# A change to a kernel

A Trainium2 kernel in raw Bass. Each change is traced through the code before it is run; then its result is given, and at the end why.

## The inputs

From the reference program:

~~~python
kernel_name = 'mk_xattn_ffn_d1_seqx_r4_77ce2e'
~~~

The reference program's inputs, by name, type and shape:

~~~text
x: float32 [16, 128, 512]
ctx_1024: float32 [16, 128, 256]
L0_xattn_Wq: float32 [512, 512]
L0_xattn_bq: float32 [512]
L0_xattn_Wk: float32 [256, 512]
L0_xattn_bk: float32 [512]
L0_xattn_Wv: float32 [256, 512]
L0_xattn_bv: float32 [512]
L0_xattn_Wkv_dca: float32 [256, 1024]
L0_xattn_bkv_dca: float32 [1024]
L0_xattn_qn_w: float32 [32]
L0_xattn_qn_b: float32 [32]
L0_xattn_kn_w: float32 [32]
L0_xattn_kn_b: float32 [32]
L0_xattn_kn_dca_w: float32 [32]
L0_xattn_kn_dca_b: float32 [32]
L0_xattn_Wo: float32 [512, 512]
L0_xattn_bo: float32 [512]
L0_ffn_kernel: float32 [512, 512]
L0_ffn_bias: float32 [512]
~~~

## The kernel

This version passes the check below. Parts that the changes do not touch are left out, as marked.

~~~python
from contextlib import ExitStack
import numpy as np
import concourse.bass as bass
from concourse import mybir
FP32 = mybir.dt.float32
FP32R = mybir.dt.float32r
FP16 = mybir.dt.float16
BF16 = mybir.dt.bfloat16
I32 = mybir.dt.int32
ALU = mybir.AluOpType
ACT = mybir.ActivationFunctionType
AX = mybir.AxisListType
class Batch:
    def __init__(self, const, reg=None):
        self.const, self.reg = const, reg
        self.parity = const % 2
    def back(self, n):
        return Batch(self.const - n, self.reg)
    def has(self, n):
# ... lines 20 to 25 stand in the diff
        if self.reg is None:
            return n * self.const + k
        return self.reg * (2 * n) + (n * self.const + k)
class Signal:
    def __init__(self, sem, per_batch=1, step=1):
        self.sem, self.n, self.step = sem, per_batch, step
    def of(self, batch, k=None):
        k = self.n if k is None else k
        return self.sem, batch.scaled(self.n * self.step, k * self.step)
class ParitySignal:
    def __init__(self, sems, step=16):
        self.sems, self.step = sems, step
    def sem(self, batch):
        return self.sems[batch.parity]
    def of(self, batch):
        return self.sems[batch.parity], self.step * (batch.const // 2 + 1)
def xattn_ffn(nc, x, ctx, Wq, bq, Wk, bk, Wv, bv, Wkv_dca, bkv_dca, qn_w, qn_b, kn_w, kn_b,
              kn_dca_w, kn_dca_b, Wo, bo, ffn_kernel, ffn_bias, out, dca_scratch, stack_scratch):
    B, T, D = x.shape
    CD = ctx.shape[2]
    DCA = 16
    MAIN = ctx.shape[1] - DCA
    H = 16
    HD = D // H
    P = 128
    XC, YC = D // P, CD // P
    G = 4
    HG = H // G
    VW = 2 * HD + 2
# ... lines 55 to 60 left out
    with ExitStack() as stack:
        def sb(name, shape, dt=FP32):
            return stack.enter_context(nc.sbuf_tensor(name, shape, dt))
        def signal(name, per_batch=1, step=1):
            return Signal(stack.enter_context(nc.semaphore(name)), per_batch, step)
        def parity_signal(name, step=16):
# ... lines 67 to 73 stand in the diff
        wo_raw = sb("wo_raw", [P, XC, D])
        wd_raw = sb("wd_raw", [P, YC, 2, D])
        wq_hi, wq_lo = sb("wq_hi", [P, XC, D], FP32R), sb("wq_lo", [P, XC, D], FP32R)
        wk_hi, wk_lo = sb("wk_hi", [P, YC, D], FP32R), sb("wk_lo", [P, YC, D], FP32R)
        wv_hi, wv_lo = sb("wv_hi", [P, YC, D], FP32R), sb("wv_lo", [P, YC, D], FP32R)
        wo_hi, wo_lo = sb("wo_hi", [P, XC, D], FP32R), sb("wo_lo", [P, XC, D], FP32R)
        head_mean = sb("head_mean", [P, 4, XC, H])
        prob_store = sb("prob_store", [P, 2, D])
        bias_heads, bias_mean = sb("bias_heads", [3 * H, HD]), sb("bias_mean", [3 * H, 1])
# ... lines 83 to 88 stand in the diff
        bound = sb("bound", [P, 2])
        top = sb("top", [P, 4])
        pow2 = sb("pow2", [P, 2], I32)
        pow2_inv = sb("pow2_inv", [P, 2])
        exp_scale = sb("exp_scale", [P, 1])
        sel = sb("sel", [P, H, P], BF16)
        bv_rows = sb("bv_rows", [8, P])
# ... lines 96 to 102 stand in the diff
        fk_scale = sb("fk_scale", [P, D])
        fb_row = sb("fb_row", [P, D])
        fb_stat = sb("fb_stat", [P, 4])
        minus_round = sb("minus_round", [P, 1])
        y_dca = sb("y_dca", [P, 2, CD])
        y_dcaT = sb("y_dcaT", [P, 2, YC, P])
        kv_dca = sb("kv_dca", [P, 2, 2, D])
        dca_ss, dca_small = sb("dca_ss", [P, 2, H]), sb("dca_small", [P, 6, 2, H])
        kdca_hi, kdca_lo = sb("kdca_hi", [P, XC, 2 * P], FP16), sb("kdca_lo", [P, XC, 2 * P], FP16)
# ... lines 112 to 114 left out
        xT_hi, xT_lo = sb("xT_hi", [P, XC, P], FP32R), sb("xT_lo", [P, XC, P], FP32R)
        yT_hi, yT_lo = sb("yT_hi", [P, YC, P], FP32R), sb("yT_lo", [P, YC, P], FP32R)
# ... lines 117 to 119 left out
        q_sq, k_sq, q_n, k_n = (spent[1][:, i] for i in range(4))
# ... lines 121 to 128 left out
        x_plus = y_dca[:].rearrange("p j n -> p (j n)")
        x_res = (y_dcaT[:].rearrange("p j c n -> p (j c n)"), sb("x_res", [P, D])[:])
        q_raw = sb("q_raw", [P, 2, D])
        probs = prob_store[:].rearrange("p a (h n) -> p a h n", n=P)
        k_raw = sb("k_raw", [P, 2, D])
        v_aug = sb("v_aug", [P, 2, H, VW])
        qk_ss, qk_small = sb("qk_ss", [P, 2, H]), sb("qk_small", [P, 6, 2, H])
        q_hi, q_lo = sb("q_hi", [P, XC, P], FP16), sb("q_lo", [P, XC, P], FP16)
        k_hi, k_lo = sb("k_hi", [P, XC, P], FP16), sb("k_lo", [P, XC, P], FP16)
        q_stack = sb("q_stack", [P, 2, HG, XC, P], FP16)
        k_stack = sb("k_stack", [P, 2, HG, XC, P], FP16)
# ... lines 140 to 144 left out
        cT_hi, cT_lo = sb("cT_hi", [P, XC, P], FP32R), sb("cT_lo", [P, XC, P], FP32R)
# ... lines 146 to 150 left out
        biases_in, norms_in, bv_in, bo_in = (signal(n) for n in ("biases_in", "norms_in", "bv_in", "bo_in"))
        fk_in, fb_in, dca_stored = signal("fk_in"), signal("fb_in"), signal("dca_stored")
        pool_steps, dve_steps = signal("pool_steps"), signal("dve_steps")
        bias_parted = signal("bias_parted")
        idents_made, tiles_made, sel_made = signal("idents_made"), signal("tiles_made"), signal("sel_made")
        ydcaT_ready, ydcaT_copied = signal("ydcaT_ready"), signal("ydcaT_copied")
# ... lines 157 to 160 left out
        wklo_ready, wqlo_ready, wvlo_ready, wolo_ready = (
            signal(n) for n in ("wklo_ready", "wqlo_ready", "wvlo_ready", "wolo_ready"))
        bias_split_ready, affine_ready = signal("bias_split_ready"), signal("affine_ready")
# ... lines 164 to 169 left out
        outb_ready, out_bias_ready = signal("outb_ready"), signal("out_bias_ready")
# ... lines 171 to 174 left out
        xres_loaded = parity_signal("xres_loaded")
# ... lines 176 to 180 left out
        xn_ready, xplus_ready = signal("xn_ready"), signal("xplus_ready")
# ... lines 182 to 185 left out
        kraw_ready, qraw_ready, vaug_ready = signal("kraw_ready"), signal("qraw_ready"), signal("vaug_ready")
        ksq_ready, qsq_ready = signal("ksq_ready"), signal("qsq_ready")
        kss_ready, qss_ready = signal("kss_ready"), signal("qss_ready")
# ... lines 189 to 206 left out
        attn_ready, x1_ready = signal("attn_ready"), signal("x1_ready")
        ln2_steps = signal("ln2_steps", 8)
        fcent_ready, frnd_ready, fint_ready = signal("fcent_ready"), signal("frnd_ready"), signal("fint_ready")
        fT_ready, fintT_ready, ffn_ready = signal("fT_ready"), signal("fintT_ready"), signal("ffn_ready")
        z_ready, zs_ready = signal("z_ready"), signal("zs_ready")
# ... lines 212 to 217 stand in the diff
        def key_heads(n):
            return wkv_raw[:, n].rearrange("p c (h s d) -> p c h s d", s=2, d=HD)[:, :, :, 0]
        def value_heads(n):
            return wkv_raw[:, n].rearrange("p c (h s d) -> p c h s d", s=2, d=HD)[:, :, :, 1]
        def stages(t, reg=None):
            found = []
            for ahead in (3, 2, 1, 0, -1, -2):
                c = t + ahead
                found.append(Batch(c, reg) if reg is not None or 0 <= c < B else None)
            return found
        def run(engine, step, setup=None):
# ... lines 229 to 234 left out
        def _(sp):
            def load(into, dst, src):
                sp.dma_start(dst, src).then_inc(into.sem, 16)
            def row(v, n=P):
                return v.rearrange("(a n) -> a n", a=1).to_broadcast([n, v.shape[0]])
# ... lines 240 to 245 left out
            for i in range(2):
                load(wkv_in, wkv_raw[:, i], chunked((Wk, Wv)[i]))
            load(wq_in, wq_raw[:], chunked(Wq))
            tokens(1)
            load(wo_in, wo_raw[:], chunked(Wo))
            load(fk_in, fk_raw[:], chunked(ffn_kernel))
            sp.wait_ge(tiles_made.sem, 8)
            sp.wait_ge(bias_parted.sem, 1)
            for part in range(3):
# ... lines 255 to 261 stand in the diff
            def flat(t):
                return t.rearrange("p c n -> p (c n)")
            def store(E):
                sp.wait_ge(*result_ready.of(E))
                sp.dma_start(out[E.index()], result).then_inc(stored.sem, 16)
            def step(L, A, N, Bt, C, D):
                if L is not None and L.has(2):
                    prev = L.back(2)
                    sp.wait_ge(*xn_ready.of(prev))
                    sp.dma_start(x_in[:, L.parity], x[L.index()]).then_inc(x_loaded.sem(L), 16)
                    sp.wait_ge(*yT_ready.of(prev))
                    sp.dma_start(y_in[:, L.parity], ctx[L.index()]).then_inc(y_loaded.sem(L), 16)
                if N is not None:
                    put = stack_scratch[N.parity]
                    pair = put.rearrange("w s (d g) n -> w (s d) (g n)", g=HG)
                    k_to, q_to = rows(k_stack[:, N.parity]), rows(q_stack[:, N.parity])
# ... lines 278 to 292 left out
                    for copy in range(2):
                        sp.dma_start(k_to[2 * HD * copy:2 * HD * (copy + 1)], pair[0]).then_inc(kstack_in.sem(N), 16)
# ... lines 295 to 301 left out
                    if N.has(2):
                        sp.wait_ge(*xplus_ready.of(N.back(2)))
                    sp.dma_start(x_res[N.parity], x[N.index()]).then_inc(xres_loaded.sem(N), 16)
# ... lines 305 to 310 left out
                    sp.dma_start(v_aug[MAIN:P, N.parity, :, HD:2 * HD],
# ... lines 312 to 315 left out
            sp.wait_ge(tiles_made.sem, 8)
            run(sp, step)
            store(Batch(B - 1))
            sp.wait_ge(stored.sem, 16 * B)
# ... lines 320 to 340 stand in the diff
            g.memset(max_parts[:], 0.0).then_inc(tiles_made.sem, 1)
            g.memset(minus_half[:], -0.5).then_inc(tiles_made.sem, 1)
            g.memset(qk_ss[:], 1.0).then_inc(tiles_made.sem, 1)
            def blocks(t):
# ... lines 345 to 351 stand in the diff
                        pool.wait_ge(sel_made.sem, 2)
                    for seg, lo, hi in ((0, 0, MAIN), (1, MAIN, P)):
                        part = sel[:, :, lo:hi]
                        g.affine_select(out=part, in_=part, compare_op=ALU.not_equal, fill=1.0, base=-seg - r0,
# ... lines 356 to 359 left out
            def low_values():
                pool.wait_ge(wvhi_ready.sem, 2)
                for n in range(2):
                    g.tensor_tensor(value_half(wv_lo[:], n), value_heads(n), value_half(wv_hi[:].bitcast(FP32), n),
                                    ALU.subtract).then_inc(wvlo_ready.sem, 1)
            def step(L, A, N, Bt, C, D):
                def centred():
                    if C is not None:
# ... lines 368 to 376 left out
                        g.tensor_scalar(f_cent, x1[:, C.const % 4], f_small[:, 0:1], 1.0, ALU.add, ALU.mult
# ... lines 378 to 385 left out
                def dca_columns():
# ... lines 387 to 389 left out
                    g.tensor_copy(k_hi[:, :, MAIN:P], kdca_hi[:, :, cols]).then_inc(dcacols_ready.sem, 1)
                    g.tensor_copy(k_lo[:, :, MAIN:P], kdca_lo[:, :, cols]).then_inc(dcacols_ready.sem, 1)
                def combine(gr):
# ... lines 393 to 395 left out
                    g.tensor_tensor(ctx_out[:, HG * gr:HG * (gr + 1)], seg_out[:, gr % 2, :, 0], seg_out[:, gr % 2, :, 1],
                                    ALU.add).then_inc(ctx_ready.sem, 1)
# ... lines 398 to 404 left out
                if N is not None:
# ... lines 406 to 416 left out
                    low(k_lo, k_n, k_hi, kn_ready, khi_ready, k_put, klo_ready, MAIN)
                centred()
                if D is not None:
# ... lines 420 to 422 left out
                    g.tensor_scalar(f_yr, f_y, f_small[:, 13:14], ROUND, ALU.mult, ALU.add
                                    ).then_inc(yrnd_ready.sem, 1)
                if C is not None:
                    pool.wait_ge(*ln2_steps.of(C, 7))
                    if C.has(1):
# ... lines 428 to 440 stand in the diff
                    combine(1)
                if L is not None:
                    p = L.parity
                    if L.first():
# ... lines 445 to 449 left out
                        pool.wait_ge(*xT_ready.of(L.back(2)))
                    pool.wait_ge(*ln1_rstd.of(L))
                    g.tensor_scalar(x_norm[:, p], x_in[:, p], x_small[:, 0:1], x_small[:, 2:3], ALU.add, ALU.mult
                                    ).then_inc(xn_ready.sem, 1)
# ... lines 454 to 459 stand in the diff
            s = nc.scalar
            def copy(dst, src):
                return s.activation(dst, src, ACT.Copy)
            def load(into, dst, src):
                act.dma_start(dst, src).then_inc(into.sem, 16)
            def k_half(b):
                return b.rearrange("(h s d) -> h s d", s=2, d=HD)[:, 0]
            load(biases_in, bias_heads[0:H], bq.rearrange("(h d) -> h d", d=HD))
            load(biases_in, bias_heads[H:H + H // 2], k_half(bk))
            load(biases_in, bias_heads[H + H // 2:2 * H], k_half(bv))
            load(biases_in, bias_heads[2 * H:3 * H], bkv_dca[0:D].rearrange("(h d) -> h d", d=HD))
            for n, w in enumerate((qn_w, qn_b, kn_w, kn_b, kn_dca_w, kn_dca_b)):
                load(norms_in, norm_w[:, n], w.rearrange("(a n) -> a n", a=1).to_broadcast([P, HD]))
            for j in range(2):
                load(dca_in, y_dca[:, j], ctx[8 * j:8 * (j + 1), MAIN:, :])
            load(wd_in, wd_raw[:].rearrange("p c s n -> p c (s n)"), Wkv_dca.rearrange("(c p) n -> p c n", p=P))
            for n, b in enumerate((bk, bv)):
                load(bv_in, bv_rows[2 * n:2 * n + 2].rearrange("c (h d) -> c h d", d=HD),
                     b.rearrange("(c h s d) -> c h s d", c=2, s=2, d=HD)[:, :, 1])
            load(bv_in, bv_rows[4:8, :], bkv_dca[D:2 * D].rearrange("(c n) -> c n", n=P))
            s.preload_act_table_set("natural_log_exp_and_others")
            def setup_keys():
                for n in range(2):
                    act.wait_ge(wkv_centred.sem, n + 1)
                    copy(value_half(wk_hi[:], n), key_heads(n)).then_inc(wkhi_ready.sem, 1)
            def setup_transposed():
                act.wait_ge(ydcaT_ready.sem, 1)
                copy(y_dcaT[:].rearrange("p j c n -> p (j c n)"), bank[7][:, :]).then_inc(ydcaT_copied.sem, 1)
            def setup_weights():
                for half in range(2):
                    act.wait_ge(wq_centred.sem, half + 1)
                    part = slice(XC // 2 * half, XC // 2 * (half + 1))
                    copy(wq_hi[:, part], wq_raw[:, part]).then_inc(wqhi_ready.sem, 1)
                for n in range(2):
                    act.wait_ge(wkv_in.sem, 16 * 2)
                    copy(value_half(wv_hi[:], n), value_heads(n)).then_inc(wvhi_ready.sem, 1)
            def setup_squares():
                for j in range(2):
                    act.wait_ge(kvdca_ready.sem, j + 1)
                    copy(kv_dca[:, j, 0], bank[4 + j][:, :]).then_inc(kvdca_copied.sem, 1)
                act.wait_ge(kvdca_copied.sem, 2)
                s.activation(dca_sq[:], kv_dca[:, :, 0], ACT.Square).then_inc(dcasq_ready.sem, 1)
            def setup_values():
                for j in range(2):
                    act.wait_ge(kvdca_ready.sem, j + 3)
                    copy(kv_dca[:, j, 1], bank[7 - j][:, :]).then_inc(kvdca_copied.sem, 1)
# ... lines 506 to 510 left out
            def setup_wo():
                act.wait_ge(wo_in.sem, 16)
                copy(wo_hi[:], wo_raw[:]).then_inc(wohi_ready.sem, 1)
            def setup_dca():
                act.wait_ge(affine_ready.sem, 2)
                for j in range(2):
                    act.wait_ge(dcaT_ready.sem, j + 1)
                    src = bank[4 + j][:, :]
                    s.activation(dca_n[:, j], src, ACT.Identity, bias=affine[:, 5:6], scale=affine[:, 4:5]
                                 ).then_inc(dcan_ready.sem, 1)
                    s.activation(kdca_hi[:, :, P * j:P * (j + 1)], src.rearrange("p (c n) -> p c n", n=P), ACT.Identity,
                                 bias=affine[:, 5:6], scale=affine[:, 4:5]).then_inc(dcahi_ready.sem, 1)
            def setup_ffn():
                act.wait_ge(fwide_ready.sem, 1)
                copy(fk_scale[:], bank[6][:, :]).then_inc(fkscale_ready.sem, 1)
                copy(fk_inv[:], bank[7][:, :]).then_inc(fkscale_ready.sem, 1)
            def step(L, A, N, Bt, C, D):
# ... lines 528 to 544 left out
                def normed(T_ready, bk, keys, first_col, n, n_ready, lo_done):
# ... lines 546 to 552 left out
                    s.activation(n.rearrange("p (c n) -> p c n", n=P)[:, :, 0:keys], src, ACT.Identity, bias=shift,
                                 scale=gain).then_inc(n_ready.sem, 1)
                def high(hi, n, n_ready, keys, put, done):
# ... lines 556 to 558 left out
                    copy(hi[:, :, 0:keys], n.rearrange("p (c n) -> p c n", n=P)[:, :, 0:keys]).then_inc(done.sem, 1)
                if N is not None:
# ... lines 561 to 564 left out
                    copy(v_aug[0:MAIN, N.parity, :, 0:HD],
                         bank[3][0:MAIN, :].rearrange("p (h d) -> p h d", d=HD)).then_inc(vaug_ready.sem, 1)
                if A is not None:
# ... lines 568 to 570 left out
                    copy(flat(yT_hi[:]), bank[1][:, 0:CD]).then_inc(yhi_ready.sem, 1)
# ... lines 572 to 576 left out
                    copy(flat(xT_hi[:]), bank[0][:, :]).then_inc(xhi_ready.sem, 1)
                    if A.first():
                        setup_weights()
                if N is not None:
                    if N.first():
                        setup_dca()
                    normed(kT_ready, 6, MAIN, 2, k_n, kn_ready, klo_ready)
                    normed(qT_ready, 2, P, 0, q_n, qn_ready, qlo_ready)
                    high(k_hi, k_n, kn_ready, MAIN, k_put, khi_ready)
                if Bt is not None:
# ... lines 587 to 589 left out
                    copy(maxT[:], bank[1][:, :].bitcast(BF16)[:, 0:P]).then_inc(maxT_ready.sem, 1)
# ... lines 591 to 593 left out
                        setup_wo()
                if A is not None:
                    act.wait_ge(*k_ready.of(A))
                    if A.has(2):
# ... lines 598 to 603 stand in the diff
                    expo(1)
                if A is not None:
                    act.wait_ge(*q_ready.of(A))
                    if A.has(2):
                        act.wait_ge(*qt_ready.of(A.back(2)))
# ... lines 609 to 622 stand in the diff
                    act.wait_ge(*frnd_ready.of(C))
                    if C.has(1):
                        act.wait_ge(*fT_ready.of(C.back(1)))
# ... lines 626 to 638 stand in the diff
                if N is not None and N.first():
                    setup_ffn()
                if D is not None:
                    act.wait_ge(*yrnd_ready.of(D))
                    if D.has(1):
                        act.wait_ge(*result_ready.of(D.back(1)))
                    s.activation(f_u, f_yr, ACT.Relu, bias=minus_round[:, 0:1]).then_inc(u_ready.sem, 1)
# ... lines 646 to 651 left out
                if Bt is not None:
# ... lines 653 to 655 left out
                    copy(flat(cT_hi[:]), bank[6][:, :]).then_inc(chi_ready.sem, 1)
            run(act, step, {-2: setup_keys, -1: setup_heads})
        @block.vector
        def _(dve):
# ... lines 660 to 673 left out
            def centre(heads, means, done, parts=1):
                link(v.tensor_reduce(means, heads, AX.X, ALU.add))
# ... lines 676 to 682 left out
            def low_keys(n):
                dve.wait_ge(wkhi_ready.sem, n + 1)
                v.tensor_tensor(value_half(wk_lo[:], n), key_heads(n), value_half(wk_hi[:].bitcast(FP32), n),
                                ALU.subtract).then_inc(wklo_ready.sem, 1)
            def low_queries():
                for half in range(2):
                    dve.wait_ge(wqhi_ready.sem, half + 1)
                    part = slice(XC // 2 * half, XC // 2 * (half + 1))
                    v.tensor_tensor(wq_lo[:, part], wq_raw[:, part], wq_hi[:, part].bitcast(FP32), ALU.subtract
                                    ).then_inc(wqlo_ready.sem, 1)
            def low_output():
                dve.wait_ge(wohi_ready.sem, 1)
                v.tensor_tensor(wo_lo[:], wo_raw[:], wo_hi[:].bitcast(FP32), ALU.subtract).then_inc(wolo_ready.sem, 1)
            def setup_biases():
                dve.wait_ge(biases_in.sem, 64)
                link(v.tensor_reduce(bias_mean[:], bias_heads[:], AX.X, ALU.add))
                link(v.tensor_scalar(bias_mean[:], bias_mean[:], 1.0 / HD, None, ALU.mult))
                link(v.tensor_scalar(bias_heads[:], bias_heads[:], bias_mean[:, 0:1], None, ALU.subtract))
                for part in range(3):
                    cast = v.tensor_copy(bias_parts[:, part], bias_heads[:])
                    if part < 2:
                        link(cast)
                        link(v.tensor_tensor(bias_heads[:], bias_heads[:], bias_parts[:, part], ALU.subtract))
                    else:
                        cast.then_inc(bias_parted.sem, 1)
            def setup_norms():
                dve.wait_ge(norms_in.sem, 16 * 6)
                for n in range(3):
                    link(v.tensor_reduce(bound[:, 0:2], norm_w[:, 2 * n:2 * n + 2], AX.X, ALU.max,
                                         apply_absolute_value=True))
                    link(v.scalar_tensor_tensor(top[:, n:n + 1], bound[:, 0:1], float(HD) ** 0.5, bound[:, 1:2],
                                                ALU.mult, ALU.add))
# ... lines 715 to 720 left out
            def setup_keys():
                setup_biases()
                dve.wait_ge(wkv_in.sem, 16 * 2)
                for n in range(2):
                    centre(key_heads(n), head_mean[:, 1 + n, 0:YC, 0:H // 2], wkv_centred)
                for n in range(2):
                    low_keys(n)
            def setup_queries():
                dve.wait_ge(wd_in.sem, 16)
                centre(wd_raw[:, :, 0].rearrange("p c (h d) -> p c h d", d=HD), head_mean[:, 0, 0:YC], wd_centred)
# ... lines 731 to 734 left out
            def setup_squares():
                dve.wait_ge(dcasq_ready.sem, 1)
                link(v.tensor_reduce(dca_ss[:], dca_sq[:].rearrange("p j (h d) -> p j h d", d=HD), AX.X, ALU.add))
                v.tensor_scalar(dca_small[:, 0], dca_ss[:], 1.0 / HD, HEAD_EPS, ALU.mult, ALU.add
                                ).then_inc(dcass_ready.sem, 1)
            def setup_affine():
# ... lines 741 to 746 left out
                v.tensor_tensor(bv_sum[:], bv_cols[:, 0:XC], bv_cols[:, XC:2 * XC], ALU.add
# ... lines 748 to 761 left out
                dve.wait_ge(fkT_ready.sem, 1)
                link(v.tensor_reduce(fk_cols[:, 0], bank[7][:, :].rearrange("p (c n) -> p c n", n=P), AX.X, ALU.max))
                link(v.tensor_scalar(fk_cols[:, 0], fk_cols[:, 0], TINY, 1.0 / QMAX, ALU.max, ALU.mult))
                v.reciprocal(fk_cols[:, 1], fk_cols[:, 0]).then_inc(fcols_ready.sem, 1)
# ... lines 766 to 772 stand in the diff
                link(v.tensor_scalar(fb_stat[:, 1:2], fb_stat[:, 0:1], TINY, 1.0 / QMAX, ALU.max, ALU.mult))
                link(v.reciprocal(fb_stat[:, 2:3], fb_stat[:, 1:2]))
                link(v.tensor_scalar(fb_row[:], fb_row[:], fb_stat[:, 2:3], ROUND, ALU.mult, ALU.add))
                v.tensor_scalar(fb_row[:], fb_row[:], ROUND, fb_stat[:, 1:2], ALU.subtract, ALU.mult
# ... lines 777 to 780 left out
                v.tensor_scalar(fk_int[:], fk_raw[:], ROUND, ROUND, ALU.add, ALU.subtract
# ... lines 782 to 785 left out
            def newton(k, a, guess, out_at):
# ... lines 787 to 790 left out
                return v.scalar_tensor_tensor(out_at, a, 1.5, guess, ALU.add, ALU.mult)
            def row_scale(b):
                return f_small[:, 12 + 2 * b.parity:13 + 2 * b.parity]
            def finish(E):
# ... lines 795 to 797 left out
                v.scalar_tensor_tensor(result, f_u, row_scale(E), x1[:, E.const % 4], ALU.mult, ALU.add
                                       ).then_inc(result_ready.sem, 1)
            def step(L, A, N, Bt, C, D):
                def maxima(gr):
# ... lines 802 to 806 left out
                    for seg, lo, hi in ((0, 0, MAIN), (1, MAIN, P)):
                        v.tensor_reduce(neg_max[:, HG * gr:HG * (gr + 1), seg], s4[:, :, lo:hi], AX.X, ALU.max,
                                        negate=True).then_inc(max_ready.sem, 1)
                def normalise(gr):
                    dve.wait_ge(*pv_ready.of(Bt, gr + 1))
                    pv = bank[6 + gr % 2][:, 0:HG * VW].rearrange("p (h n) -> p h n", n=VW)
                    v.reciprocal(rden[:, gr % 2], pv[:, :, 2 * HD:VW]).then_inc(rden_ready.sem, 1)
# ... lines 814 to 828 left out
                def sum_squares(n, rows, sq, sq_ready, done):
# ... lines 830 to 834 left out
                    v.tensor_reduce(qk_ss[0:rows, n], grouped(sq[0:rows]), AX.X, ALU.add).then_inc(done.sem, 1)
                if N is not None:
                    dve.wait_ge(*qss_ready.of(N))
                    dve.wait_ge(*kss_ready.of(N))
# ... lines 839 to 841 left out
                    chain(N, head_steps, 1, v.tensor_scalar(qk_small[:, 0], qk_ss[:], 1.0 / HD, HEAD_EPS,
                                                            ALU.mult, ALU.add))
                if C is not None:
                    low_part(cT_lo, cT_hi, bank[6][:, :], chi_ready, attn_ready, C, clo_ready)
                if N is not None:
# ... lines 847 to 857 left out
                    v.tensor_tensor(head_inner(k_t[0:MAIN]), by_head(k_raw[0:MAIN, N.parity]),
                                    wide(qk_small[0:MAIN, 5, 1]), ALU.mult).then_inc(kt_ready.sem, 1)
                    if N.has(1):
                        dve.wait_ge(*qT_ready.of(N.back(1)))
                    v.tensor_tensor(head_inner(q_t), by_head(q_raw[:, N.parity]), wide(qk_small[:, 5, 0]), ALU.mult
                                    ).then_inc(qt_ready.sem, 1)
                if A is not None:
                    low_part(yT_lo, yT_hi, bank[1][:, 0:CD], yhi_ready, v_ready, A, ylo_ready)
# ... lines 866 to 878 left out
                if A is not None:
                    low_part(xT_lo, xT_hi, bank[0][:, :], xhi_ready, q_ready, A, xlo_ready)
                if C is not None:
# ... lines 882 to 885 left out
                    dve.wait_ge(*xplus_ready.of(C))
                    if C.has(4):
                        dve.wait_ge(*result_ready.of(C.back(4)))
                    v.tensor_tensor(x1[:, C.const % 4], bank[7][:, :], x_plus, ALU.add).then_inc(x1_ready.sem, 1)
                if C is not None:
                    dve.wait_ge(*x1_ready.of(C))
                    if C.has(1):
                        dve.wait_ge(*z_ready.of(C.back(1)))
                    v.bn_stats(f_stat[:], x1[:, C.const % 4]).then_inc(ln2_steps.sem, 1)
                if C is not None:
# ... lines 896 to 898 left out
                    v.tensor_scalar(f_small[:, 1:2], f_mv[:, 1:2], LN_EPS, None, ALU.add).then_inc(ln2_steps.sem, 1)
                if D is not None:
# ... lines 901 to 903 left out
                    v.tensor_tensor_reduce(f_y, f_z, fb_row[:], 1.0, TINY, ALU.add, ALU.max, f_small[:, 11:12]
# ... lines 905 to 909 left out
                if L is not None:
# ... lines 911 to 913 left out
                    v.bn_stats(x_stat[:], x_in[:, L.parity]).then_inc(ln1_steps.sem, 1)
# ... lines 915 to 936 left out
                if L is not None:
# ... lines 938 to 940 left out
                    v.tensor_scalar(x_small[:, 1:2], x_mv[:, 1:2], LN_EPS, None, ALU.add).then_inc(ln1_steps.sem, 1)
# ... lines 942 to 952 left out
                if A is not None:
                    if A.first():
                        setup_squares()
                    sum_squares(1, MAIN, k_sq, ksq_ready, kss_ready)
# ... lines 957 to 964 left out
                    maxima(0)
                    maxima(1)
            run(dve, step, {-2: setup_keys, -1: setup_affine})
            finish(Batch(B - 1))
# ... lines 969 to 986 stand in the diff
                    for c in range(YC):
                        last = tr(bank[7][:, P * (YC * j + c):P * (YC * j + c + 1)], y_dca[:, j, P * c:P * (c + 1)],
                                  ident[:])
                last.then_inc(ydcaT_ready.sem, 1)
            def setup_keys():
                pe.wait_ge(ydcaT_copied.sem, 1)
                pe.wait_ge(wd_centred.sem, 1)
                for j in range(2):
                    for c in range(YC):
                        mm(bank[4 + j][:, :], y_dcaT[:, j, c, :], wd_raw[:, c, 0, :], start=c == 0, stop=False)
                    mm(bank[4 + j][:, :], ones3[:], bias_split[:, 2], start=False, stop=True).then_inc(kvdca_ready.sem, 1)
            def setup_values():
                for j in range(2):
                    if j:
                        pe.wait_ge(*kn_ready.of(Batch(0)))
# ... lines 1002 to 1007 stand in the diff
                    mm(bank[6][:, n:n + 1], norm_rows[0:1, n].rearrange("a d g -> a (d g)"), ident[0:1, 0:1],
                       start=True, stop=True)
                pe.wait_ge(bv_in.sem, 16 * 3)
                tr(bank[6][:, 8:16], bv_rows[:], ident[0:8, 0:8]).then_inc(gcols_ready.sem, 1)
            def setup_dca():
                for j in range(2):
                    pe.wait_ge(dcat_ready.sem, j + 1)
                    for c in range(XC):
                        last = tr(bank[4 + j][:, P * c:P * (c + 1)], dca_t[:, j, P * c:P * (c + 1)], ident[:])
                    last.then_inc(dcaT_ready.sem, 1)
            def setup_output():
                pe.wait_ge(fkabs_ready.sem, 1)
                pe.wait_ge(kvdca_copied.sem, 4)
                for c in range(XC):
                    last = tr(bank[7][:, P * c:P * (c + 1)], fk_abs[:, P * c:P * (c + 1)], ident[:])
                last.then_inc(fkT_ready.sem, 1)
                pe.wait_ge(fcols_ready.sem, 1)
                pe.wait_ge(bv_sum_ready.sem, 1)
                for n in range(2):
                    for c in range(XC):
                        last = tr(bank[6 + n][:, P * c:P * (c + 1)],
                                  fk_cols[:, n, c:c + 1].to_broadcast([P, P]), ident[:])
                last.then_inc(fwide_ready.sem, 1)
                pe.wait_ge(wo_in.sem, 16)
                pe.wait_ge(fkscale_ready.sem, 2)
                for c in range(XC):
                    last = mm(bank[7][:, :], bv_sum[:, c:c + 1].to_broadcast([P, P]), wo_raw[:, c, :],
                              start=c == 0, stop=c == XC - 1)
                last.then_inc(outb_ready.sem, 1)
            def step(L, A, N, Bt, C, D):
                def scores(gr):
# ... lines 1039 to 1043 left out
                    for h in range(HG):
                        last = mm(bank[4 + gr % 2][:, P * h:P * (h + 1)], q_stack[:, b.parity, h, gr],
                                  k_stack[:, b.parity, h, gr], start=True, stop=True)
                    last.then_inc(scores_ready.sem, 1)
                def shifted(gr):
                    if gr >= 2:
                        pe.wait_ge(*probs_ready.of(Bt, gr - 1))
                    for h in range(HG):
                        hh = HG * gr + h
                        at = bank[4 + gr % 2][:, P * h:P * (h + 1)]
                        mm(at, k_stack[:, Bt.parity, h, gr], q_stack[:, Bt.parity, h, gr], start=True, stop=False)
                        last = mm(at, sel[:, hh], maxT[:], start=False, stop=True)
                    last.then_inc(shifted_ready.sem, 1)
                def weigh(gr):
# ... lines 1058 to 1064 left out
                    if gr == 1 and Bt.first():
                        pe.wait_ge(out_bias_ready.sem, 1)
                    if gr == 1 and Bt.has(1):
                        pe.wait_ge(*x1_ready.of(Bt.back(1)))
                    if gr >= 2:
                        pe.wait_ge(*seg_ready.of(Bt, gr - 1))
                    for h in range(HG):
                        last = mm(bank[6 + gr % 2][:, VW * h:VW * (h + 1)], probs[:, gr % 2, h],
                                  v_aug[:, Bt.parity, HG * gr + h], start=True, stop=True)
                    last.then_inc(pv_ready.sem, 1)
                if Bt is not None:
                    if Bt.first():
                        pe.wait_ge(sel_made.sem, 4)
# ... lines 1078 to 1083 stand in the diff
                    pe.wait_ge(*xn_ready.of(A))
                    if C is not None and C.has(1):
                        pe.wait_ge(*z_ready.of(C.back(1)))
                    elif A.has(1):
                        pe.wait_ge(*xlo_ready.of(A.back(1)))
                    for c in range(XC):
                        last = tr(bank[0][:, P * c:P * (c + 1)], x_norm[:, p, P * c:P * (c + 1)], ident[:])
                    last.then_inc(xT_ready.sem, 1)
# ... lines 1092 to 1094 left out
                    scores(2)
                    scores(3)
                if C is not None:
                    if C.first():
# ... lines 1099 to 1105 stand in the diff
                        setup_dca()
                        pe.wait_ge(affine_ready.sem, 2)
                        pe.wait_ge(bv_sum_ready.sem, 1)
                    pe.wait_ge(*kt_ready.of(N))
                    for c in range(XC):
                        last = tr(bank[6][:, P * c:P * c + MAIN], k_t[0:MAIN, P * c:P * (c + 1)], ident[0:MAIN, 0:MAIN])
                    last.then_inc(kT_ready.sem, 1)
                    pe.wait_ge(*qt_ready.of(N))
                    pe.wait_ge(*qraw_ready.of(N))
                    for c in range(XC):
                        last = tr(bank[2][:, P * c:P * (c + 1)], q_t[:, P * c:P * (c + 1)], ident[:])
                    last.then_inc(qT_ready.sem, 1)
                if Bt is not None:
                    pe.wait_ge(*maxhi_ready.of(Bt))
                    pe.wait_ge(*maxlo_ready.of(Bt))
                    if A is not None:
                        pe.wait_ge(*yhi_ready.of(A))
                        pe.wait_ge(*ylo_ready.of(A))
                    tr(bank[1][:, :].bitcast(BF16)[:, 0:P], max_parts[:], identb[:]).then_inc(maxP_ready.sem, 1)
                if A is not None:
# ... lines 1126 to 1139 stand in the diff
                        pe.wait_ge(wqlo_ready.sem, 1)
                    pe.wait_ge(*xhi_ready.of(A))
# ... lines 1142 to 1148 stand in the diff
                    shifted(0)
                    shifted(1)
# ... lines 1151 to 1157 stand in the diff
                if N is not None and N.first():
                    setup_values()
                    setup_output()
                if Bt is not None:
# ... lines 1162 to 1167 left out
                if C is not None:
# ... lines 1169 to 1171 left out
                    for c in range(XC):
                        last = tr(bank[1][:, :].bitcast(BF16)[:, P * c:P * (c + 1)], f_int[:, P * c:P * (c + 1)], identb[:])
                    last.then_inc(fT_ready.sem, 1)
                if Bt is not None:
                    weigh(3)
                if C is not None:
# ... lines 1178 to 1180 left out
                    for c in range(XC):
                        last = mm(bank[0][:, :], f_intT[:, c, :], fk_int[:, c, :], start=c == 0, stop=c == XC - 1)
                    last.then_inc(ffn_ready.sem, 1)
# ... lines 1184 to 1188 left out
                if Bt is not None:
                    pe.wait_ge(*ctx_ready.of(Bt))
                    pe.wait_ge(*seg_ready.of(Bt))
                    for c in range(XC):
                        last = tr(bank[6][:, P * c:P * (c + 1)],
                                  ctx_out[:, HG * c:HG * (c + 1)].rearrange("p h d -> p (h d)"), ident[:])
                    last.then_inc(cT_ready.sem, 1)
                if A is not None:
# ... lines 1197 to 1203 stand in the diff
        "L0_xattn_Wkv_dca", "L0_xattn_bkv_dca", "L0_xattn_qn_w", "L0_xattn_qn_b", "L0_xattn_kn_w", "L0_xattn_kn_b",
        "L0_xattn_kn_dca_w", "L0_xattn_kn_dca_b", "L0_xattn_Wo", "L0_xattn_bo", "L0_ffn_kernel", "L0_ffn_bias"]
def kernel(**inputs):
    import concourse.bacc as bacc
# ... lines 1208 to 1217 left out
    stacks = nc.dram_tensor("stack_scratch", (2, 2, 2, 128, 512), FP16, kind="Internal").ap()
# ... lines 1219 to 1221 left out
~~~

## The check

Each version is built for the chip and then run in the instruction-level simulator with its race detector on. The run must end, and the outputs must be finite and agree with the reference within bounds. A version can fail by a data race, a semaphore race, a deadlock, NaN or inf, wrong values, a read of memory that it has not written, or a refusal by the build. The simulator fills memory that was never written with NaN and refuses most reads of bytes that still belong to an earlier tile.

## Change 1, to the kernel above

~~~diff
--- before.py
+++ after.py
@@ -20,6 +20,8 @@
         return self.reg is not None or self.const >= n
     def first(self):
         return self.reg is None and self.const == 0
+    def second(self):
+        return self.reg is None and self.const == 1
     def index(self):
         return self.const if self.reg is None else self.reg * 2 + self.const
     def scaled(self, n, k):
@@ -67,7 +69,6 @@
             return ParitySignal([stack.enter_context(nc.semaphore(f"{name}{p}")) for p in range(2)], step)
         bank = [stack.enter_context(nc.psum_tensor(f"bank{i}", [P, 512], FP32)) for i in range(8)]
         ident = sb("ident", [P, P])
-        ident16 = sb("ident16", [P, P], FP16)
         identb = sb("identb", [P, P], BF16)
         wq_raw = sb("wq_raw", [P, XC, D])
         wkv_raw = sb("wkv_raw", [P, 2, YC, D])
@@ -83,6 +84,7 @@
         bias_parts = sb("bias_parts", [3 * H, 3, HD], BF16)
         bias_split = sb("bias_split", [P, 3, D], BF16)
         ones3 = sb("ones3", [P, P], BF16)
+        bias_full = sb("bias_full", [P, 2, D])
         norm_rows = sb("norm_rows", [1, 6, HD, HG])
         affine = sb("affine", [P, 6])
         norm_w = sb("norm_w", [P, 6, HD])
@@ -96,7 +98,6 @@
         bv_cols = sb("bv_cols", [P, 2 * XC])
         bv_sum = sb("bv_sum", [P, XC])
         out_bias = sb("out_bias", [P, D])
-        bo_row = sb("bo_row", [P, D])
         fk_raw = sb("fk_raw", [P, XC, D])
         fk_cols, fk_inv = sb("fk_cols", [P, 2, XC]), sb("fk_inv", [P, D])
         fk_int = sb("fk_int", [P, XC, D], BF16)
@@ -212,6 +213,8 @@
         yscale_steps = signal("yscale_steps", 3)
         yrnd_ready, u_ready, result_ready = signal("yrnd_ready"), signal("u_ready"), signal("result_ready")
         stored = signal("stored", 1, 16)
+        bias_made, bias_copied = signal("bias_made"), signal("bias_copied")
+        ksum_ready, qsum_ready = signal("ksum_ready"), signal("qsum_ready")
         block = stack.enter_context(nc.Block())
         def value_half(t, n):
             return t.rearrange("p c (n h d) -> p n c h d", n=2, d=HD)[:, n]
@@ -255,7 +258,7 @@
                 load(bias_split_ready, bias_split[part:part + 1].rearrange("a b (h d) -> a (b h) d", d=HD),
                      bias_parts[:, part])
             load(fb_in, fb_row[:], row(ffn_bias))
-            load(bo_in, bo_row[:], row(bo))
+            load(bo_in, out_bias[:], row(bo))
             dca_rows = dca_scratch.rearrange("(b r) n -> b r n", r=DCA)
             def rows(t):
                 return t.rearrange("p g c n -> p (g c n)")
@@ -320,21 +323,21 @@
         @block.gpsimd
         def _(pool):
             g = nc.gpsimd
-            idents = (ident, ident16, identb)
+            idents = (ident, identb)
             for t in idents:
                 g.memset(t[:], 0.0).then_inc(pool_steps.sem, 1)
-            pool.wait_ge(pool_steps.sem, 3)
+            pool.wait_ge(pool_steps.sem, 2)
             for t in idents:
                 g.affine_select(out=t[:], in_=t[:], compare_op=ALU.not_equal, fill=1.0, base=0,
                                 pattern=[[-1, P]], channel_multiplier=1).then_inc(idents_made.sem, 1)
             g.memset(ones3[:], 0.0).then_inc(pool_steps.sem, 1)
-            pool.wait_ge(pool_steps.sem, 4)
+            pool.wait_ge(pool_steps.sem, 3)
             g.memset(ones3[0:3, :], 1.0).then_inc(tiles_made.sem, 1)
             g.memset(bias_split[:], 0.0).then_inc(tiles_made.sem, 1)
             g.memset(v_aug[:], 0.0).then_inc(pool_steps.sem, 1)
+            pool.wait_ge(pool_steps.sem, 4)
+            g.memset(v_aug[:, :, :, 2 * HD + 1:VW], 1.0).then_inc(pool_steps.sem, 1)
             pool.wait_ge(pool_steps.sem, 5)
-            g.memset(v_aug[:, :, :, 2 * HD + 1:VW], 1.0).then_inc(pool_steps.sem, 1)
-            pool.wait_ge(pool_steps.sem, 6)
             g.memset(v_aug[0:MAIN, :, :, 2 * HD + 1:VW], 0.0).then_inc(tiles_made.sem, 1)
             g.memset(v_aug[0:MAIN, :, :, 2 * HD:2 * HD + 1], 1.0).then_inc(tiles_made.sem, 1)
             g.memset(minus_round[:], -ROUND).then_inc(tiles_made.sem, 1)
@@ -345,7 +348,7 @@
                 return t.rearrange("p (c n) -> p c n", n=P)
             def setup_rows():
                 g.memset(sel[:], 0.0).then_inc(pool_steps.sem, 1)
-                pool.wait_ge(pool_steps.sem, 7)
+                pool.wait_ge(pool_steps.sem, 6)
                 for n, r0 in enumerate((0, 32)):
                     pool.wait_ge(tiles_made.sem, 8)
                     if n:
@@ -428,13 +431,15 @@
                         pool.wait_ge(*fint_ready.of(C.back(1)))
                     g.tensor_scalar(f_rnd, f_cent, f_small[:, 8:9], ROUND, ALU.mult, ALU.add
                                     ).then_inc(frnd_ready.sem, 1)
-                if Bt is not None:
-                    if Bt.first():
-                        pool.wait_ge(out_bias_ready.sem, 1)
-                    pool.wait_ge(*xres_loaded.of(Bt))
-                    if Bt.has(1):
-                        pool.wait_ge(*x1_ready.of(Bt.back(1)))
-                    g.tensor_tensor(x_plus, x_res[Bt.parity], out_bias[:], ALU.add).then_inc(xplus_ready.sem, 1)
+                if A is not None:
+                    if A.first():
+                        pool.wait_ge(bias_copied.sem, 2)
+                    pool.wait_ge(*kraw_ready.of(A))
+                    g.tensor_tensor(k_raw[0:MAIN, A.parity], k_raw[0:MAIN, A.parity], bias_full[0:MAIN, 1], ALU.add
+                                    ).then_inc(ksum_ready.sem, 1)
+                    pool.wait_ge(*qraw_ready.of(A))
+                    g.tensor_tensor(q_raw[:, A.parity], q_raw[:, A.parity], bias_full[:, 0], ALU.add
+                                    ).then_inc(qsum_ready.sem, 1)
                 if Bt is not None:
                     combine(0)
                 if Bt is not None:
@@ -454,6 +459,13 @@
                 if Bt is not None:
                     combine(2)
                     combine(3)
+                if Bt is not None:
+                    if Bt.first():
+                        pool.wait_ge(out_bias_ready.sem, 1)
+                    pool.wait_ge(*xres_loaded.of(Bt))
+                    if Bt.has(1):
+                        pool.wait_ge(*x1_ready.of(Bt.back(1)))
+                    g.tensor_tensor(x_plus, x_res[Bt.parity], out_bias[:], ALU.add).then_inc(xplus_ready.sem, 1)
             run(pool, step, {-2: setup_rows})
         @block.scalar
         def _(act):
@@ -598,6 +610,10 @@
                         act.wait_ge(*kt_ready.of(A.back(2)))
                     copy(k_raw[0:MAIN, A.parity], bank[3][0:MAIN, :]).then_inc(kraw_ready.sem, 1)
                     if A.first():
+                        for n, made in ((1, bank[1]), (0, bank[7])):
+                            act.wait_ge(bias_made.sem, 2 - n)
+                            copy(bias_full[:, n], made[:, :]).then_inc(bias_copied.sem, 1)
+                    if A.first():
                         setup_squares()
                 if Bt is not None:
                     expo(0)
@@ -609,14 +625,6 @@
                     copy(q_raw[:, A.parity], bank[2][:, :]).then_inc(qraw_ready.sem, 1)
                 if N is not None and N.first():
                     setup_values()
-                if A is not None:
-                    act.wait_ge(*kraw_ready.of(A))
-                    if A.first():
-                        act.wait_ge(wklo_ready.sem, 2)
-                        act.wait_ge(wvlo_ready.sem, 2)
-                    if A.has(1):
-                        act.wait_ge(*kss_ready.of(A.back(1)))
-                    s.activation(k_sq[0:MAIN], k_raw[0:MAIN, A.parity], ACT.Square).then_inc(ksq_ready.sem, 1)
                 if Bt is not None:
                     expo(2)
                 if C is not None:
@@ -626,13 +634,21 @@
                     s.activation(f_int[:], f_rnd, ACT.Identity, bias=minus_round[:, 0:1]).then_inc(fint_ready.sem, 1)
                 if Bt is not None:
                     expo(3)
+                if A is not None:
+                    act.wait_ge(*ksum_ready.of(A))
+                    if A.first():
+                        act.wait_ge(wklo_ready.sem, 2)
+                        act.wait_ge(wvlo_ready.sem, 2)
+                    if A.has(1):
+                        act.wait_ge(*kss_ready.of(A.back(1)))
+                    s.activation(k_sq[0:MAIN], k_raw[0:MAIN, A.parity], ACT.Square).then_inc(ksq_ready.sem, 1)
                 if C is not None:
                     act.wait_ge(*fT_ready.of(C))
                     if C.has(1):
                         act.wait_ge(*ffn_ready.of(C.back(1)))
                     copy(flat(f_intT[:]), bank[1][:, :].bitcast(BF16)[:, 0:P * XC]).then_inc(fintT_ready.sem, 1)
                 if A is not None:
-                    act.wait_ge(*qraw_ready.of(A))
+                    act.wait_ge(*qsum_ready.of(A))
                     if A.has(1):
                         act.wait_ge(*qss_ready.of(A.back(1)))
                     s.activation(q_sq, q_raw[:, A.parity], ACT.Square).then_inc(qsq_ready.sem, 1)
@@ -766,7 +782,7 @@
             def setup_output():
                 dve.wait_ge(outb_ready.sem, 1)
                 dve.wait_ge(bo_in.sem, 16)
-                v.tensor_tensor(out_bias[:], bank[7][:, :], bo_row[:], ALU.add).then_inc(out_bias_ready.sem, 1)
+                v.tensor_tensor(out_bias[:], bank[7][:, :], out_bias[:], ALU.add).then_inc(out_bias_ready.sem, 1)
             def setup_ffn():
                 dve.wait_ge(fb_in.sem, 16)
                 link(v.tensor_reduce(fb_stat[:, 0:1], fb_row[:], AX.X, ALU.max, apply_absolute_value=True))
@@ -969,18 +985,16 @@
         @block.tensor
         def _(pe):
             mm, tr = nc.tensor.matmul, nc.tensor.transpose
-            def split_product(dst, xT_h, xT_l, w_h, w_l, chunks, bias, m):
+            def split_product(dst, xT_h, xT_l, w_h, w_l, chunks, m):
                 first = chunks[0] == 0
                 end = xT_h.shape[1] - 1
                 for c in chunks:
                     for a, w in ((xT_h, w_h), (xT_h, w_l), (xT_l, w_h)):
                         last = mm(dst, a[:, c, 0:m], w[:, c, :], start=first,
-                                  stop=bias is None and c == end and a is xT_l)
+                                  stop=c == end and a is xT_l)
                         first = False
-                if bias is not None and chunks[-1] == end:
-                    last = mm(dst, ones3[:, 0:m], bias, start=False, stop=True)
                 return last
-            pe.wait_ge(idents_made.sem, 3)
+            pe.wait_ge(idents_made.sem, 2)
             def setup_transposed():
                 pe.wait_ge(dca_in.sem, 16 * 2)
                 for j in range(2):
@@ -1002,6 +1016,11 @@
                     for c in range(YC):
                         last = mm(bank[7 - j][:, :], y_dcaT[:, j, c, :], wd_raw[:, c, 1, :], start=c == 0, stop=c == YC - 1)
                     last.then_inc(kvdca_ready.sem, 1)
+            def setup_biases():
+                pe.wait_ge(bias_split_ready.sem, 48)
+                pe.wait_ge(ydcaT_copied.sem, 1)
+                for n, to in ((1, bank[1]), (0, bank[7])):
+                    mm(to[:, :], ones3[:], bias_split[:, n], start=True, stop=True).then_inc(bias_made.sem, 1)
             def setup_columns():
                 pe.wait_ge(rows_made.sem, 1)
                 for n in range(6):
@@ -1078,6 +1097,8 @@
                 if A is not None:
                     p = A.parity
                     pe.wait_ge(*y_loaded.of(A))
+                    if A.second():
+                        pe.wait_ge(bias_copied.sem, 2)
                     for c in range(YC):
                         last = tr(bank[1][:, P * c:P * (c + 1)], y_in[:, p, P * c:P * (c + 1)], ident[:])
                     last.then_inc(yT_ready.sem, 1)
@@ -1099,7 +1120,7 @@
                         pe.wait_ge(wolo_ready.sem, 1)
                     pe.wait_ge(*chi_ready.of(C))
                     pe.wait_ge(*clo_ready.of(C))
-                    split_product(bank[7][:, :], cT_hi, cT_lo, wo_hi, wo_lo, range(XC), None, P
+                    split_product(bank[7][:, :], cT_hi, cT_lo, wo_hi, wo_lo, range(XC), P
                                   ).then_inc(attn_ready.sem, 1)
                 if N is not None:
                     if N.first():
@@ -1126,14 +1147,14 @@
                     if A.first():
                         pe.wait_ge(wklo_ready.sem, 2)
                         pe.wait_ge(tiles_made.sem, 8)
-                        pe.wait_ge(bias_split_ready.sem, 48)
                     pe.wait_ge(*yhi_ready.of(A))
                     pe.wait_ge(*ylo_ready.of(A))
                     if N is not None:
                         pe.wait_ge(*vaug_ready.of(N))
-                    split_product(bank[3][0:MAIN, :], yT_hi, yT_lo, wk_hi, wk_lo, range(YC), bias_split[:, 1], MAIN
+                    split_product(bank[3][0:MAIN, :], yT_hi, yT_lo, wk_hi, wk_lo, range(YC), MAIN
                                   ).then_inc(k_ready.sem, 1)
                     if A.first():
+                        setup_biases()
                         setup_keys()
                 if A is not None:
                     if A.first():
@@ -1142,7 +1163,7 @@
                     pe.wait_ge(*xlo_ready.of(A))
                     if N is not None:
                         pe.wait_ge(*qn_ready.of(N))
-                    split_product(bank[2][:, :], xT_hi, xT_lo, wq_hi, wq_lo, range(XC // 2), bias_split[:, 0], P)
+                    split_product(bank[2][:, :], xT_hi, xT_lo, wq_hi, wq_lo, range(XC // 2), P)
                 if Bt is not None:
                     pe.wait_ge(*maxT_ready.of(Bt))
                     pe.wait_ge(*max_ready.of(Bt))
@@ -1151,7 +1172,7 @@
                 if A is not None:
                     if A.first():
                         pe.wait_ge(wqlo_ready.sem, 2)
-                    split_product(bank[2][:, :], xT_hi, xT_lo, wq_hi, wq_lo, range(XC // 2, XC), bias_split[:, 0], P
+                    split_product(bank[2][:, :], xT_hi, xT_lo, wq_hi, wq_lo, range(XC // 2, XC), P
                                   ).then_inc(q_ready.sem, 1)
                     if A.first():
                         setup_columns()
@@ -1197,7 +1218,7 @@
                     if A.first():
                         pe.wait_ge(wvlo_ready.sem, 2)
                     pe.wait_ge(*kraw_ready.of(A))
-                    split_product(bank[3][0:MAIN, :], yT_hi, yT_lo, wv_hi, wv_lo, range(YC), None, MAIN
+                    split_product(bank[3][0:MAIN, :], yT_hi, yT_lo, wv_hi, wv_lo, range(YC), MAIN
                                   ).then_inc(v_ready.sem, 1)
             run(pe, step)
 _INS = ["x", "ctx_1024", "L0_xattn_Wq", "L0_xattn_bq", "L0_xattn_Wk", "L0_xattn_bk", "L0_xattn_Wv", "L0_xattn_bv",
~~~

### Trace

1. Hunks in order.
- `second()` is added to `Batch`.
- `ident16` and `bo_row` go; `bias_full [P, 2, D]` comes.
- Signals `bias_made`, `bias_copied`, `ksum_ready`, `qsum_ready` are added.
- SP loads `bo` into `out_bias`.
- Pool setup: two identities, and `pool_steps` waits one lower each.
- Pool step: in-place bias adds on `k_raw` and `q_raw`; `x_plus` moves behind `combine(3)`.
- ACT: copies of `bank[1]` and `bank[7]` into `bias_full`; `k_sq` moves behind `expo(3)` and waits `ksum_ready`; `q_sq` waits `qsum_ready`.
- DVE: `out_bias` is updated in place.
- PE: `split_product` loses its bias, `idents_made` is waited at 2, `setup_biases` uses banks 1 and 7, `A.second()` waits `bias_copied`, and the `bias_split_ready` wait moves.

2. Pool counters. Two identity memsets give `pool_steps` 2, and the wait is 2. The `ones3` memset gives 3, wait 3. The `v_aug` memset gives 4, wait 4; the column memset gives 5, wait 5; `sel` gives 6, wait 6. `idents_made` reaches 2, as PE waits. `tiles_made`: ones3, bias_split, two on v_aug, minus_round, max_parts, minus_half and qk_ss make 8, unchanged. No count disagrees.

3. Removed names. The transposes printed use `ident` or `identb`; `bo_row` was read only in DVE `setup_output`. The calls of `split_product` (output, k, two for q, v) all lose the argument. Its stop flag needs `c == end and a is xT_l`; the third pair of the last chunk is `(xT_l, w_h)`, so the final matmul stops the group. For q, `range(0,2)` starts with True and `range(2,4)` with False and ends at c=3. The groups are whole.

4. Space. With D=512 and four-byte elements, `bias_full` adds 4096 bytes per partition, `bo_row` frees 2048 and `ident16` 256: net +1792. Several allocations are left out, so the total cannot be formed; this remains a small open risk.

5. Bias value. `ones3` has rows 0 to 2 at 1.0 and the rest at 0. `mm(to, ones3, bias_split[:, n])` therefore sums the three bf16 parts on all 128 rows. Index 1 (bank 1) is the key bias and 0 (bank 7) the query bias; the adds use `bias_full[0:MAIN, 1]` for k and `[:, 0]` for q, matching the removed `bias_split[:, 1]` and `[:, 0]`. v had None before.

6. Are the inputs of `setup_biases` ready? PE waits `tiles_made` 8 ahead of the k product, then `bias_split_ready` 48 = 3 loads of 16 inside `setup_biases`. `setup_keys`, which reads `bias_split[:, 2]`, follows it. The removed wait is thus restored before every reader.

7. Bank 1 at t=-2 (L=1, A=0, others None). PE transposed y into bank 1; ACT reads it for `yT_hi` and DVE for `yT_lo`. PE waits `yhi_ready` and `ylo_ready` before the k product, so both reads are over when `setup_biases` overwrites it. Bank 7 held the y_dca transposes, read by ACT; `ydcaT_copied` 1 closes that.

8. Does anything overwrite banks 1 or 7 before ACT has copied them? The rest of t=-2 on PE uses banks 4, 5 (`setup_keys`), 2 (q), 6 (`setup_columns`) and 3 (v). At t=-1, A is batch 1: `A.second()` waits `bias_copied` 2 before the bank 1 transposes. N.first implies a python-time batch with reg None there, so `second()` is true. Bank 7 is next written by `setup_values`, later in the same PE step, behind the same wait. Both banks are covered.

9. Semaphore values. PE increments `bias_made` for bank 1 then bank 7; ACT waits 2-1=1 for n=1 and 2-0=2 for n=0. The Trainium skill says matmuls complete in program order, so value 1 means bank 1. Pool waits `bias_copied` 2, both increments.

10. Could ACT hang at t=-2? It waits `bias_made` after the k_raw copy. PE needs 48 from SP, whose loads wait Pool's tiles and DVE's `bias_parted`, none needing ACT's later work. `ydcaT_copied` comes from ACT `setup_transposed`, whose call is not printed; it must precede `setup_squares`, which needs kvdca results resting on it, and no call stands between the k_raw copy and `setup_squares`. It is therefore earlier.

11. In-place adds. The ACT copy increments `kraw_ready`, Pool waits it, adds, and increments `ksum_ready`. ACT `k_sq` waits that, DVE reduces after `ksq_ready`, and `k_t` is made after `kss_ready`, so DVE reads biased bytes after Pool. The q side has the same chain through `qsum_ready` and `qss_ready`. The next write of a parity slot waits `kt_ready` or `qt_ready` of A.back(2). PE still waits `kraw_ready` and `qraw_ready`, rightly, since it only reuses banks 3 and 2. Each add is SBUF only, legal on GpSimd; partitions 0:112 match the slices.

12. Does Pool's wait for `qraw_ready` close a cycle in a middle step? ACT's q_raw copy follows `expo(0)` and `expo(1)`, which need `shifted(0)`, `shifted(1)`. PE issues q's second half directly after those, ahead of `weigh`. None needs this step's `combine`. Pool's earlier `f_rnd`, `k_lo` and `f_yr` were already ahead of `combine(0)`. At t=-2, `low_values` may sit behind the A block, but only v and `k_sq` need `wvlo_ready`, not q.

13. `k_sq` behind `expo(3)`: ACT needs `ksum_ready`, and Pool's k add waits ACT's earlier k_raw copy and, for the first batch, `bias_copied` 2. The `wklo` and `wvlo` waits moved with the block, so the aliased weight memory stays guarded, also for the later `q_sq`. DVE reduces k late in its step; `expo(3)` needs weights of group 1, and some normalise lines between are left out. In the printed lines nothing ahead of `k_sq` depends on the k reduction. At t=-1, `setup_ffn` stands after `q_sq`; its `qsum` needs the q product of batch 1, which PE issues before `setup_output`. No loop there.

14. `x_plus` at the end of Pool's step t: its readers are DVE's C block at t+1 and SP's N block, where N.back(2)=t-1 was finished by Pool one step earlier. It waits x1 of t-1, which DVE makes in step t from `x_plus` of t-1. The last one, B-1, is made at t=B-1 and used at t=B. The order holds.

15. `out_bias`: DMA, `bo_in` 16, DVE adds `bank[7]` in place with equal patterns, then `out_bias_ready`, waited by Pool. One PSUM operand is legal.

16. Forecast: the riskiest access is the reuse of banks 1 and 7 after the bias product, closed by `if A.second(): pe.wait_ge(bias_copied.sem, 2)`. What remains is the unformed space total and some unprinted lines. A pass is expected.

Verdict before the run: it passes the check (chance of passing: 84 in 100).

### Result

The version passed the check. It also gave the right result on a Trainium2 chip.

## Why change 1 passed

A near version failed with a data race:

~~~text
PsumBankConflict: PSUM bank conflict (core 0): PE WRITE(bank7) and the earlier Activation READ(bank7) both use PSUM bank 7, partitions 0-31, and nothing orders them: the earlier instruction is Activation instruction #20 and engine PE is only synchronized with Activation instructions through #19.
Prior Instruction I-1315 : ACT Activation wait:S[ydcaT_ready]>=1 out=[dt.float32@y_dcaT_set:[[512, 128], [1, 512]]] in=[dt.float32@bank7_set:[[512, 128], [1, 512]], 0, 1, 0] func=ActivationFunctionType.Copy  update:S[ydcaT_copied]++1
[cut]
~~~

From that version to this one:

~~~diff
--- before.py
+++ after.py
@@ -1019,4 +1019,5 @@
             def setup_biases():
                 pe.wait_ge(bias_split_ready.sem, 48)
+                pe.wait_ge(ydcaT_copied.sem, 1)
                 for n, to in ((1, bank[1]), (0, bank[7])):
                     mm(to[:, :], ones3[:], bias_split[:, n], start=True, stop=True).then_inc(bias_made.sem, 1)
~~~

The easiest place to break is the start of `setup_biases`. PE's `setup_transposed` puts the `y_dca` transposes in `bank[7]`, and ACT copies them out with `copy(y_dcaT[:]..., bank[7][:, :])`, which increments `ydcaT_copied`. The change calls `setup_biases` ahead of `setup_keys`, whose first line is the older wait on that signal. The new product then writes `bank[7]`. Only `pe.wait_ge(ydcaT_copied.sem, 1)` inside `setup_biases` puts ACT's read before that write.

The near version lacks exactly this line. Its message names the pair: a PE write of bank 7 and Activation instruction #20, I-1315, whose update is `ydcaT_copied` and whose output is `y_dcaT`. PE was synchronized only through Activation #19. The deciding rule comes from the message: two engines' accesses to one PSUM bank and quadrant must be ordered. The PSUM page says the same, and that the chip raises a collision instead of stalling. In the kernel before the change, the wait in `setup_keys` stood before PE's next printed write of bank 7; the key bias product that preceded it went to `bank[3]`.

After the product, `bias_made` orders ACT's copies into `bias_full`, and `if A.second(): pe.wait_ge(bias_copied.sem, 2)` guards the reuse of banks 1 and 7. Omitting that second wait is not run.

The trace in hindsight. The forecast was right. Step 7 decided it: it named the ACT read of the `y_dca` transposes in bank 7 and closed it with `ydcaT_copied` 1, the line the near version lacks. Step 16 ranked another wait, `A.second()`, as the riskiest; that is a different real guard, and no run tests its absence. No step's conclusion is false, but step 14 wrongly counts SP's N block among the readers of `x_plus`: SP only waits `xplus_ready` before it overwrites `x_res`. Step 4 could not form the space total; the pass settles that it fits. Step 10 inferred where `setup_transposed` is called, and steps 12 and 13 leaned on unprinted parts of `low_values`, `expo` and the normalise lines; the pass settles that no deadlock arises there. The chip run also gave the right result.

To carry over. When a setup product is inserted ahead of a function that begins with a wait, check whether the product writes a PSUM bank that another engine is still reading and that only that later wait protects. The wait must stand before the first new write of the bank.
